# A change to a kernel

A Trainium2 kernel in Tile for eight cores. Each change is traced through the code before it is run; then its result is given, and at the end why.

## The inputs

From the reference program:

~~~python
kernel_name = 'mk_conv_seq_d2_conv_nchw256_842cee'
~~~

The reference program's inputs, by name, type and shape, before any split over the cores:

~~~text
x: bfloat16 [4, 256, 64, 64]
L0_conv_Wq: bfloat16 [32, 256]
L0_conv_Wk: bfloat16 [32, 256]
L0_conv_Wv: bfloat16 [256, 256]
L0_conv_Wo: bfloat16 [256, 256]
L0_conv_gamma: bfloat16 [1]
L1_conv_mag_w: bfloat16 [256, 256]
L1_conv_mag_b: bfloat16 [256]
L1_conv_phase_w: bfloat16 [512, 512]
L1_conv_phase_b: bfloat16 [512]
L1_conv_mag_gamma: bfloat16 [256]
L1_conv_mag_beta: bfloat16 [256]
L1_conv_mag_mean: bfloat16 [256]
L1_conv_mag_var: bfloat16 [256]
L1_conv_phase_gamma: bfloat16 [512]
L1_conv_phase_beta: bfloat16 [512]
L1_conv_phase_mean: bfloat16 [512]
L1_conv_phase_var: bfloat16 [512]
L1_conv_alpha: bfloat16 [1]
~~~

## The kernel

This version passes the check below.

~~~python
import numpy as np
import ml_dtypes
import concourse.bass as bass
from concourse import mybir
from concourse.libnrt import PhysicalAddress, get_dma_mask_from_physical, logical_to_physical_core_id
BF = mybir.dt.bfloat16
F32 = mybir.dt.float32
ACTF = mybir.ActivationFunctionType
ALU = mybir.AluOpType
PE = mybir.EngineType.PE
DVE = mybir.EngineType.DVE
POOL = mybir.EngineType.Pool
SAFE_SCORE = 40.0
SP = mybir.EngineType.SP
ACT = mybir.EngineType.Activation
GROUPS = [list(range(8))]
def input_shard_spec():
    return {"x": (("core_a", "core_b"), None, "hbm", None)}
def _phys(arm, rank):
    base = arm.logical - arm.logical % 8
    return logical_to_physical_core_id(base + rank, arm.node_id_4)
def _route(arm, rank):
    to = _phys(arm, rank)
    pa = PhysicalAddress.from_phys(to, node_id=arm.node_id_4)
    return dict(pid=pa.pnc, routing_id=pa.rid, dma_engine_mask=get_dma_mask_from_physical(arm.pa.phys, to))
def _arrivals(arm, rank):
    return get_dma_mask_from_physical(_phys(arm, rank), arm.pa.phys).bit_count()
def senders(j):
    return [[1, 2, 3], [4, 5, 6, 7]] if j == 4 else [[1, 2, 3, 4, 5, 6, 7]]
def _constants():
    eye = np.eye(128, dtype=np.float32)
    low = np.zeros((128, 32), np.float32)
    for n in range(128):
        low[n, (n % 64) // 2] = 0.25
    block = np.tile(np.repeat(low, 2, axis=1), (1, 2))
    groups = np.repeat(np.eye(4, dtype=np.float32), 32, axis=0)
    return np.concatenate([eye, eye - block, low, groups], axis=1)
def kernel(tc, ins, outs):
    nc = tc.nc
    out = outs[0]
    x = ins["x"]
    consts = nc.inline_tensor(_constants().astype(ml_dtypes.bfloat16), name="consts")
    with (
        tc.tile_pool(name="const", bufs=1) as cp,
        tc.tile_pool(name="pp", bufs=4) as ppool,
        tc.tile_pool(name="work", bufs=2) as wp,
        tc.tile_pool(name="ps", bufs=3, space=bass.MemoryType.PSUM) as psp,
        tc.tile_pool(name="zp", bufs=1, space=bass.MemoryType.PSUM) as zpp,
    ):
        kpeer = cp.tile([128, 512], BF, name="kpeer")
        vpeer = cp.tile([128, 16, 258], BF, name="vpeer")
        pieces = [(0, 0, 8), (1, 0, 8), (2, 0, 8), (3, 0, 4), (3, 4, 4)]
        recv = [
            [cp.tile([128, len(ranks), 2, n * 64], BF, name=f"recv{j}_{k}") for k, ranks in enumerate(senders(j))]
            for j, (_, _, n) in enumerate(pieces)
        ]
        with tc.collective(
            replica_groups=GROUPS, shared_outs=[kpeer[:], vpeer[:]] + [r[:] for rs in recv for r in rs], sems=8
        ) as cc:
            _body(tc, x, ins, out, consts, cp, ppool, wp, psp, zpp, cc, kpeer, vpeer, pieces, recv)
def _body(tc, x, ins, out, consts, cp, ppool, wp, psp, zpp, cc, kpeer, vpeer, pieces, recv):
    nc = tc.nc
    cst = cp.tile([128, 292], BF, name="cst")
    wqk = cp.tile([32, 2, 256], BF, name="wqk")
    wv = cp.tile([128, 2, 256], BF, name="wv")
    wo = cp.tile([128, 2, 256], BF, name="wo")
    wm = cp.tile([128, 2, 256], BF, name="wm")
    wph = cp.tile([128, 2, 512], BF, name="wph")
    xs = cp.tile([128, 2, 2048], BF, name="xs")
    vec = cp.tile([20, 128], BF, name="vec")
    sc1 = cp.tile([128, 2], BF, name="sc1")
    xv = x[:, :, :, :].rearrange("b (ct p) h w -> p (b ct) (h w)", ct=2)
    def halves(name):
        return ins[name][:, :].rearrange("(t p) c -> p t c", p=128)
    nc.sync.dma_start(out=xs[:, 0, 0:1024], in_=xv[:, 0, 0:1024])
    nc.scalar.dma_start(out=wqk[:, 1, :], in_=ins["L0_conv_Wk"][:, :])
    nc.sync.dma_start(out=cst[:], in_=consts[:, :])
    nc.scalar.dma_start(out=wqk[:, 0, :], in_=ins["L0_conv_Wq"][:, :])
    nc.sync.dma_start(out=xs[:, 1, 0:1024], in_=xv[:, 1, 0:1024])
    nc.scalar.dma_start(out=wo[:], in_=halves("L0_conv_Wo"))
    nc.sync.dma_start(out=wv[:], in_=halves("L0_conv_Wv"))
    nc.sync.dma_start(out=sc1[:, 0:1], in_=ins["L0_conv_gamma"][:].partition_broadcast(128))
    nc.scalar.dma_start(out=xs[:, 1, 1024:2048], in_=xv[:, 1, 1024:2048])
    nc.sync.dma_start(out=xs[:, 0, 1024:2048], in_=xv[:, 0, 1024:2048])
    nc.sync.dma_start(out=sc1[:, 1:2], in_=ins["L1_conv_alpha"][:].partition_broadcast(128))
    nc.sync.dma_start(out=wph[:], in_=ins["L1_conv_phase_w"][0:256, :].rearrange("(t p) c -> p t c", p=128))
    nc.sync.dma_start(out=wm[:], in_=ins["L1_conv_mag_w"][:, :].rearrange("(t p) c -> p t c", p=128))
    names = ["b", "gamma", "beta", "mean", "var"]
    for j, pre in enumerate(["phase", "mag"]):
        for i, n in enumerate(names):
            r = (j * 5 + i) * 2
            nc.sync.dma_start(
                out=vec[r : r + 2, :], in_=ins[f"L1_conv_{pre}_{n}"][0:256].rearrange("(t p) -> t p", p=128)
            )
    eye = cst[:, 0:128]
    hl = cst[:, 128:288]
    groups = cst[:, 288:292]
    qk_t = cp.tile([128, 2, 5, 32], BF, name="qk_t")
    wo_t = cp.tile([128, 2, 256], BF, name="wo_t")
    wm_t = cp.tile([128, 2, 256], BF, name="wm_t")
    wp_t = cp.tile([128, 4, 256], BF, name="wp_t")
    at = cp.tile([128, 2, 256], BF, name="at")
    qs = [cp.tile([128, n], BF, name=f"qs{i}") for i, n in enumerate([256, 256, 512, 1024])]
    ks = cp.tile([128, 512], BF, name="ks")
    vs = cp.tile([128, 16, 258], BF, name="vs")
    xh = cp.tile([128, 2, 2048], BF, name="xh")
    xl = cp.tile([128, 2, 512], BF, name="xl")
    par = cp.tile([128, 20], F32, name="par")
    bns = cp.tile([128, 2, 2], F32, name="bns")
    bnb = cp.tile([128, 2, 2], F32, name="bnb")
    scf = cp.tile([128, 3], F32, name="scf")
    nbns = cp.tile([128, 2, 2], F32, name="nbns")
    nbnb = cp.tile([128, 2, 2], F32, name="nbnb")
    mhalf = cp.tile([128, 2, 2], F32, name="mhalf")
    xlv = xl[:].rearrange("p c (i j) -> p c i j", j=32)
    warm = cp.tile([128, 256], BF, name="warm")
    nc.vector.memset(warm[:], 0.0)
    nc.gpsimd.memset(vs[:, :, 256:258], 1.0)
    nc.gpsimd.memset(mhalf[:], -0.5)
    def ps_tile(dtype=F32):
        n = 1024 if dtype == F32 else 2048
        return psp.tile([128, n], dtype, name="ps")
    def send_to_pair(sem, moves, after=None):
        for arm in tc.SwitchCoreId(engines=[POOL], n=256):
            to = arm.logical % 8 ^ 1
            assert _arrivals(arm, to) == 16
            for dst, src in moves:
                cc.remote_dma(dst, src, remote_sem=sem, **_route(arm, to))
        cc.wait_inc(sem, 16 * len(moves), acquire=[dst for dst, _ in moves])
    with tc.manual_schedule(engines={PE, ACT, DVE}):
        idle = zpp.tile([128, 512], F32, name="z0")
        def keep_warm(n, idle=idle):
            for _ in range(n):
                nc.tensor.matmul(idle[:, 0:256], warm[:, 0:128], warm[:], start=True, stop=True)
        keep_warm(13)
        t = ps_tile(BF)
        for ct in range(2):
            for j in range(2):
                off = ct * 64 + j * 32
                nc.tensor.transpose(t[:, off : off + 32], wqk[:, j, ct * 128 : (ct + 1) * 128], eye[0:32, 0:32])
        tv = t[:, 0:128].rearrange("p (c j d) -> p c j d", c=2, j=2)
        nc.vector.tensor_copy(qk_t[:, :, 4, :], tv[:, :, 1, :])
        nc.vector.tensor_copy(qk_t[:, :, 0:4, :], tv[:, :, 0, :].unsqueeze(2).to_broadcast([128, 2, 4, 32]))
        def q_proj(c0, evacuate):
            t = ps_tile()
            for j in range(0, sum(q.shape[1] for q, _ in evacuate), 512):
                for ct in range(2):
                    nc.tensor.matmul(
                        t[:, j : j + 512],
                        qk_t[:, ct, 0:4, :].rearrange("p a b -> p (a b)"),
                        xs[:, ct, c0 + j : c0 + j + 512],
                        start=ct == 0,
                        stop=ct == 1,
                    )
            at_col = 0
            for q, copy in evacuate:
                copy(q[:], t[:, at_col : at_col + q.shape[1]])
                at_col += q.shape[1]
        def k_proj(tt):
            t = ps_tile()
            for ct in range(2):
                for g in range(4):
                    nc.tensor.matmul(
                        t[32 * g : 32 * g + 32, 0:256],
                        qk_t[:, ct, 4, :],
                        xs[:, ct, tt * 1024 + g * 256 : tt * 1024 + (g + 1) * 256],
                        start=ct == 0,
                        stop=ct == 1,
                    )
            nc.vector.tensor_copy(ks[:, tt * 256 : (tt + 1) * 256], t[:, 0:256])
        def fold_transpose():
            t = ps_tile(BF)
            for vt in range(2):
                for ot in range(2):
                    nc.tensor.transpose(
                        t[:, vt * 256 + ot * 128 : vt * 256 + ot * 128 + 128], wo[:, ot, vt * 128 : (vt + 1) * 128], eye
                    )
            nc.vector.tensor_copy(wo_t[:].rearrange("p a b -> p (a b)"), t[:, 0:512])
        def fold_matmul():
            nc.vector.tensor_copy(scf[:, 0:1], sc1[:, 0:1])
            t = ps_tile()
            for ct in range(2):
                for vt in range(2):
                    nc.tensor.matmul(
                        t[:, ct * 256 : (ct + 1) * 256],
                        wv[:, vt, ct * 128 : (ct + 1) * 128],
                        wo_t[:, vt, :],
                        start=vt == 0,
                        stop=vt == 1,
                    )
            nc.vector.tensor_scalar(at[:].rearrange("p a b -> p (a b)"), t[:, 0:512], scf[:, 0:1], None, op0=ALU.mult)
        def v_proj(mq):
            t = ps_tile()
            for j in range(4):
                m = mq * 4 + j
                for ct in range(2):
                    nc.tensor.matmul(
                        t[:, j * 256 : (j + 1) * 256],
                        xs[:, ct, m * 128 : (m + 1) * 128],
                        at[:, ct, :],
                        start=ct == 0,
                        stop=ct == 1,
                    )
            dst, src = vs[:, mq * 4 : mq * 4 + 4, 0:256], t[:].rearrange("p (j o) -> p j o", j=4)
            if mq % 2:
                nc.scalar.copy(dst, src)
            else:
                nc.vector.tensor_copy(dst, src)
        t1 = cp.tile([128, 2, 1024], BF, name="t1")
        def residual_low():
            xe = xs[:].rearrange("p c (n e) -> p c n e", e=2)
            nc.vector.tensor_tensor(t1[:], xe[:, :, :, 0], xe[:, :, :, 1], op=ALU.add)
            t1v = t1[:].rearrange("p c (i r j) -> p c i r j", r=2, j=32)
            nc.vector.tensor_tensor(xlv, t1v[:, :, :, 0, :], t1v[:, :, :, 1, :], op=ALU.add)
            nc.vector.tensor_scalar(xl[:], xl[:], 0.25, None, op0=ALU.mult)
        def residual_high(ct):
            xov = xs[:].rearrange("p c (i r j e) -> p c i r j e", r=2, j=32, e=2)
            xhv = xh[:].rearrange("p c (i r j e) -> p c i r j e", r=2, j=32, e=2)
            for r in range(2):
                nc.vector.tensor_tensor(
                    xhv[:, ct, :, r],
                    xov[:, ct, :, r],
                    xlv[:, ct].unsqueeze(3).to_broadcast([128, 16, 32, 2]),
                    op=ALU.subtract,
                )
        def prep_phase():
            t = ps_tile(BF)
            for ct in range(4):
                for ot in range(2):
                    nc.tensor.transpose(
                        t[:, ct * 256 + ot * 128 : ct * 256 + ot * 128 + 128], wph[:, ot, ct * 128 : (ct + 1) * 128], eye
                    )
            nc.vector.tensor_copy(wp_t[:].rearrange("p a b -> p (a b)"), t[:, 0:1024])
        def prep_mag():
            t = ps_tile(BF)
            for ct in range(2):
                for ot in range(2):
                    nc.tensor.transpose(
                        t[:, ct * 256 + ot * 128 : ct * 256 + ot * 128 + 128], wm[:, ot, ct * 128 : (ct + 1) * 128], eye
                    )
            nc.tensor.transpose(t[:, 512:532], vec[:], eye[0:20, 0:20])
            nc.vector.tensor_copy(wm_t[:].rearrange("p a b -> p (a b)"), t[:, 0:512])
            nc.vector.tensor_copy(par[:], t[:, 512:532])
            pv = par[:].rearrange("p (j n t) -> p j n t", j=2, n=5)
            nc.gpsimd.tensor_copy(scf[:, 1:2], sc1[:, 1:2])
            nc.gpsimd.tensor_scalar(scf[:, 2:3], sc1[:, 1:2], -1.0, None, op0=ALU.mult)
            nc.gpsimd.tensor_scalar(bns[:], pv[:, :, 4, :], 1e-5, None, op0=ALU.add)
            nc.gpsimd.tensor_tensor(bns[:], bns[:], mhalf[:], op=ALU.pow)
            nc.gpsimd.tensor_tensor(bns[:], bns[:], pv[:, :, 1, :], op=ALU.mult)
            nc.gpsimd.tensor_tensor(bnb[:], pv[:, :, 0, :], pv[:, :, 3, :], op=ALU.subtract)
            nc.gpsimd.tensor_tensor(bnb[:], bnb[:], bns[:], op=ALU.mult)
            nc.gpsimd.tensor_tensor(bnb[:], bnb[:], pv[:, :, 2, :], op=ALU.add)
            nc.gpsimd.tensor_scalar(nbns[:], bns[:], -1.0, None, op0=ALU.mult)
            nc.gpsimd.tensor_scalar(nbnb[:], bnb[:], -1.0, None, op0=ALU.mult)
        scale = 1.0 / float(np.sqrt(32.0))
        squares = cp.tile([128, 3, 512], BF, name="squares")
        norms = cp.tile([128, 2], BF, name="norms")
        top = cp.tile([1, 4], F32, name="top")
        flag = cp.tile([1, 1], mybir.dt.int32, name="flag")
        def guard_squares():
            for j, k in ((1, ks), (2, kpeer)):
                nc.vector.tensor_tensor(squares[:, j, :], k[:], k[:], op=ALU.mult)
            parts = [(0, 0, qs[0], 0, 256), (0, 256, qs[1], 0, 256), (1, 0, qs[2], 0, 512)]
            parts += [(2, 0, qs[3], 0, 512), (3, 0, qs[3], 512, 512)]
            for g, c0, q, q0, n in parts:
                a = q[32 * g : 32 * g + 32, q0 : q0 + n]
                nc.vector.tensor_tensor(squares[32 * g : 32 * g + 32, 0, c0 : c0 + n], a, a, op=ALU.mult)
        def guard_norms():
            t = ps_tile()
            for j in range(12):
                nc.tensor.matmul(
                    t[:, 4 * j : 4 * j + 4],
                    squares[:, j // 4, j % 4 * 128 : j % 4 * 128 + 128],
                    groups,
                    start=True,
                    stop=True,
                )
            nc.vector.reduce_max(norms[:, 0:1], t[:, 0:16], axis=mybir.AxisListType.X)
            nc.vector.reduce_max(norms[:, 1:2], t[:, 16:48], axis=mybir.AxisListType.X)
        def guard_flag():
            t = ps_tile(BF)
            for j in range(2):
                nc.tensor.transpose(t[0:1, j * 128 : j * 128 + 128], norms[:, j : j + 1], eye)
            nc.vector.reduce_max(
                top[:, 0:2], t[0:1, 0:256].rearrange("p (j n) -> p j n", j=2), axis=mybir.AxisListType.X
            )
            nc.vector.tensor_tensor(top[:, 2:3], top[:, 0:1], top[:, 1:2], op=ALU.mult)
            nc.vector.tensor_scalar(flag[:], top[:, 2:3], (SAFE_SCORE / scale) ** 2, None, op0=ALU.is_le)
        def shifted_attention(p_ahead, z_ahead):
            qall = cp.tile([128, 2048], BF, name="qall")
            c0 = 0
            for q in qs:
                nc.vector.tensor_copy(qall[:, c0 : c0 + q.shape[1]], q[:])
                c0 += q.shape[1]
            qn = cp.tile([128, 128], BF, name="qn")
            pn = cp.tile([128, 1024], BF, name="pn")
            pt = cp.tile([128, 8, 128], BF, name="pt")
            mx = cp.tile([128, 4], F32, name="mx")
            shift = cp.tile([128, 1], F32, name="shift")
            rc = cp.tile([128, 1], F32, name="rcs")
            zn = cp.tile([128, 256], BF, name="zn")
            def scores(t):
                ps = ps_tile()
                kk = ks if t < 2 else kpeer
                for g in range(4):
                    nc.tensor.matmul(
                        ps[:, g * 256 : (g + 1) * 256],
                        qn[32 * g : 32 * g + 32, :],
                        kk[32 * g : 32 * g + 32, (t % 2) * 256 : (t % 2) * 256 + 256],
                        start=True,
                        stop=True,
                    )
                return ps
            with tc.For_i(0, 2048, 128) as n:
                nc.vector.tensor_copy(qn[:], qall[:, bass.ds(n, 128)])
                for t in range(4):
                    nc.vector.reduce_max(mx[:, t : t + 1], scores(t)[:], axis=mybir.AxisListType.X)
                nc.vector.reduce_max(shift[:], mx[:], axis=mybir.AxisListType.X)
                nc.vector.tensor_scalar(shift[:], shift[:], -scale, None, op0=ALU.mult)
                z = zpp.tile([128, 512], F32, name="z0")
                for t in range(4):
                    nc.scalar.activation(pn[:], scores(t)[:], ACTF.Exp, scale=scale, bias=shift[:])
                    pst = ps_tile(BF)
                    for j in range(8):
                        nc.tensor.transpose(pst[:, j * 128 : j * 128 + 128], pn[:, j * 128 : j * 128 + 128], eye)
                    nc.vector.tensor_copy(pt[:].rearrange("p j n -> p (j n)"), pst[:, 0:1024])
                    vv = vs if t < 2 else vpeer
                    for j in range(8):
                        nc.tensor.matmul(
                            z[:, 0:257],
                            pt[:, j, :],
                            vv[:, (t % 2) * 8 + j, 0:257],
                            start=t == 0 and j == 0,
                            stop=t == 3 and j == 7,
                        )
                nc.vector.reciprocal(rc[:], z[:, 256:257])
                nc.vector.tensor_scalar(zn[:], z[:, 0:256], rc[:], None, op0=ALU.mult)
                pst = ps_tile(BF)
                for ct in range(2):
                    nc.tensor.transpose(pst[:, ct * 128 : ct * 128 + 128], zn[:, ct * 128 : ct * 128 + 128], eye)
                for ct in range(2):
                    xo = xs[:, ct, bass.ds(n, 128)]
                    nc.vector.tensor_tensor(xo, xo, pst[:, ct * 128 : ct * 128 + 128], op=ALU.add)
            residual_low()
            residual_high(0)
            residual_high(1)
            for q in qs:
                nc.vector.memset(q[:], 0.0)
            nc.vector.memset(vs[:, :, 0:256], 0.0)
            nc.vector.memset(vpeer[:, :, 0:256], 0.0)
            nc.vector.memset(p_ahead[:], 1.0)
            for z in z_ahead:
                nc.vector.memset(z[:], 0.0)
        ORDER = list(range(8))
        NG = 4
        STEPS = len(ORDER) * NG
        def s_group(i, t):
            p = ppool.tile([128, 4, 2, 256], BF, name="p")
            pair = [ps_tile(), ps_tile()]
            kk = ks if t < 2 else kpeer
            qq, q0 = [(qs[0], 0), (qs[1], 0), (qs[2], 0), (qs[2], 256)][i] if i < 4 else (qs[3], (i - 4) * 256)
            for u in range(2):
                for g in range(4):
                    nc.tensor.matmul(
                        pair[g // 2][:, (g % 2) * 512 + u * 256 : (g % 2) * 512 + (u + 1) * 256],
                        kk[32 * g : 32 * g + 32, (t % 2) * 256 + u * 128 : (t % 2) * 256 + (u + 1) * 128],
                        qq[32 * g : 32 * g + 32, q0 : q0 + 256],
                        start=True,
                        stop=True,
                    )
            for hh in range(2):
                nc.scalar.activation(
                    p[:, 2 * hh : 2 * hh + 2].rearrange("p a b c -> p (a b c)"), pair[hh][:], ACTF.Exp, scale=scale
                )
            return p
        zt = [None]
        def pv_group(t, p, ns=(0, 1), new=True, between=(), gs=range(4)):
            if t == 0 and new:
                zt[0] = [zpp.tile([128, 512], F32, name=f"z{n}") for n in range(2)]
                if ns[0] == 1:
                    zt[0].reverse()
            vv = vs if t < 2 else vpeer
            for n in ns:
                if n == ns[-1]:
                    for f in between:
                        f()
                for g in gs:
                    for u in range(2):
                        nc.tensor.matmul(
                            zt[0][n][:, 0:257],
                            p[:, g, u, n * 128 : (n + 1) * 128],
                            vv[:, (t % 2) * 8 + g * 2 + u, 0:257],
                            start=t == 0 and g == 0 and u == 0,
                            stop=t == 3 and g == 3 and u == 1,
                        )
        def normalise(z, n):
            zs = wp.tile([128, 256], BF, name=f"zs{n}")
            rc = wp.tile([128, 1], F32, name=f"rc{n}")
            nc.vector.reciprocal(rc[:], z[n][:, 256:257])
            nc.vector.tensor_scalar(zs[:], z[n][:, 0:256], rc[:], None, op0=ALU.mult)
            return zs
        bands = {}
        def split_block(i, zs):
            b = i // 2
            if b not in bands:
                bands[b] = (
                    wp.tile([128, 2, 512], BF, name="hb"),
                    wp.tile([128, 2, 128], BF, name="lb"),
                    wp.tile([128, 2, 512], BF, name="lu"),
                )
            hb, lb, _ = bands[b]
            t = ps_tile()
            n0, k = min(zs), len(zs)
            tv = t[:].rearrange("p (c f) -> p c f", c=2)[:, :, 0 : 160 * k].rearrange("p c (n f) -> p c n f", n=k)
            for n in zs:
                for ct in range(2):
                    nc.tensor.matmul(
                        tv[:, ct, n - n0, :], zs[n][:, ct * 128 : (ct + 1) * 128], hl, start=True, stop=True
                    )
            for dst, src, w, f0 in ((lb, xl, 32, 128), (hb, xh, 128, 0)):
                o = (i % 2) * 2 * w + n0 * w
                s0 = i * 2 * w + n0 * w
                nc.vector.tensor_tensor(
                    dst[:, :, o : o + k * w].rearrange("p c (n f) -> p c n f", n=k),
                    tv[:, :, :, f0 : f0 + w],
                    src[:, :, s0 : s0 + k * w].rearrange("p c (n f) -> p c n f", n=k),
                    op=ALU.add,
                )
        def bn_prelu(ps, br, w, add, dst, acts=()):
            dve = [ot for ot in range(2) if ot not in acts]
            if dve:
                u = wp.tile([128, 2, 512], BF, name="u")
                m = wp.tile([128, 2, 512], BF, name="m")
                d = slice(dve[0], dve[-1] + 1)
                uv, mv = u[:, d, 0:w], m[:, d, 0:w]
                for ot in dve:
                    sb = slice(ot, ot + 1)
                    nc.vector.tensor_scalar(
                        u[:, ot, 0:w], ps[:, ot], bns[:, br, sb], bnb[:, br, sb], op0=ALU.mult, op1=ALU.add
                    )
                nc.vector.tensor_scalar(mv, uv, 0.0, scf[:, 1:2], op0=ALU.min, op1=ALU.mult)
                if add is None:
                    nc.vector.scalar_tensor_tensor(dst[:, d], uv, 0.0, mv, op0=ALU.max, op1=ALU.add)
                elif w < 512:
                    nc.vector.scalar_tensor_tensor(mv, uv, 0.0, mv, op0=ALU.max, op1=ALU.add)
                    nc.vector.tensor_tensor(dst[:, d], mv, add[:, d], op=ALU.add)
                else:
                    nc.vector.tensor_scalar(uv, uv, 0.0, None, op0=ALU.max)
                    nc.vector.tensor_tensor(mv, mv, add[:, d], op=ALU.add)
                    nc.vector.tensor_tensor(dst[:, d], uv, mv, op=ALU.add)
            for ot in acts:
                sb = slice(ot, ot + 1)
                pos = wp.tile([128, 512], BF, name="pos")
                neg = wp.tile([128, 512], BF, name="neg")
                nc.scalar.activation(pos[:, 0:w], ps[:, ot], ACTF.Relu, scale=bns[:, br, sb], bias=bnb[:, br, sb])
                nc.scalar.activation(neg[:, 0:w], ps[:, ot], ACTF.Relu, scale=nbns[:, br, sb], bias=nbnb[:, br, sb])
                if add is not None:
                    nc.vector.tensor_tensor(pos[:, 0:w], pos[:, 0:w], add[:, ot], op=ALU.add)
                nc.vector.scalar_tensor_tensor(
                    dst[:, ot], neg[:, 0:w], scf[:, 2:3], pos[:, 0:w], op0=ALU.mult, op1=ALU.add
                )
        def conv_low(b, r0, r1, up=nc.vector.tensor_copy):
            _, lb, lu = bands[b]
            w = (r1 - r0) * 32
            lp = ps_tile()[:].rearrange("p (o f) -> p o f", o=2)[:, :, 0:w]
            for ot in range(2):
                os_ = slice(ot * 128, (ot + 1) * 128)
                for ct in range(2):
                    nc.tensor.matmul(
                        lp[:, ot], wm_t[:, ct, os_], lb[:, ct, r0 * 32 : r1 * 32], start=ct == 0, stop=ct == 1
                    )
            ls = wp.tile([128, 2, 128], BF, name="ls")
            bn_prelu(lp, 1, w, None, ls[:, :, 0:w])
            luv = lu[:, :, r0 * 128 : r1 * 128].rearrange("p o (i r j e) -> p o i r j e", r=2, j=32, e=2)
            for ot in range(2):
                for r in range(2):
                    up(
                        luv[:, ot, :, r],
                        ls[:, ot, 0:w].rearrange("p (i j) -> p i j", j=32).unsqueeze(3).to_broadcast([128, r1 - r0, 32, 2]),
                    )
        def conv_high(j, late=False, acts=()):
            b, r0, nr = pieces[j]
            hb, _, lu = bands[b]
            c0, w = r0 * 64, nr * 64
            hp = ps_tile()[:].rearrange("p (o f) -> p o f", o=2)[:, :, 0:w]
            rolled = [(0, w, c0 - 64)] if r0 else [(64, w, 0), (0, 64, 448)]
            if late:
                runs = [
                    [(0, [(128, 256, c0 + 128)]), (2, [(192, 256, c0 + 128), (0, 64, c0 - 64)])],
                    [(0, [(0, 128, c0)]), (2, [(64, 192, c0)])],
                ]
            else:
                runs = [[(0, [(0, w, c0)]), (2, rolled)]]
            def multiply(k):
                for ot in sorted(range(2), key=lambda ot: ot not in acts):
                    os_ = slice(ot * 128, (ot + 1) * 128)
                    todo = [
                        (hp[:, ot, d0:d1], wp_t[:, t + ct, os_], hb[:, ct, s0 : s0 + d1 - d0])
                        for t, segs in runs[k]
                        for ct in range(2)
                        for d0, d1, s0 in segs
                    ]
                    if late and k == 0:
                        todo.insert(0, (hp[:, ot], warm[:, 0:128], warm[:, 0:w]))
                    for n, (o, l, r) in enumerate(todo):
                        nc.tensor.matmul(
                            o, l, r, start=k == 0 and n == 0, stop=k == len(runs) - 1 and n == len(todo) - 1
                        )
            def finish():
                mine = cp.tile([128, 2, w], BF, name=f"mine{j}")
                bn_prelu(hp, 0, w, lu[:, :, c0 : c0 + w], mine[:], acts)
                return mine
            multiply(0)
            if not late:
                return finish()
            return lambda: (multiply(1), finish())[1]
        def deliver(j, mine):
            b, r0, nr = pieces[j]
            last = j == len(pieces) - 1
            for arm in tc.SwitchCoreId(engines=[POOL, SP] + ([ACT] if last else []), n=256):
                rank = arm.logical % 8
                for k, ranks in enumerate(senders(j)):
                    if rank in ranks:
                        cc.remote_dma(
                            recv[j][k][:, ranks.index(rank)], mine[:], remote_sem=cc.sems[2 + j + k], **_route(arm, 0)
                        )
                if rank:
                    continue
                cc.wait_entry_barrier(synchronizes=[r[:] for r in recv[j]])
                row = b * 8 + r0
                view = out[:, :, :, :].rearrange("b (t p) (hh h) w -> b p hh t h w", p=128, hh=2)[:, :, :, :, row : row + nr, :]
                view = view.rearrange("b p hh t h w -> b p hh t (h w)")
                nc.sync.dma_start(out=view[0, :, 0], in_=mine[:])
                for k, ranks in enumerate(senders(j)):
                    cc.wait_inc(cc.sems[2 + j + k], sum(_arrivals(arm, r) for r in ranks), acquire=[recv[j][k][:]])
                    if ranks[0] == 1:
                        nc.sync.dma_start(out=view[0, :, 1], in_=recv[j][k][:, 0])
                    for n, r in enumerate(ranks):
                        if r >= 2 and r % 2 == 0:
                            eng = nc.scalar if last and r % 4 == 2 else nc.sync
                            eng.dma_start(out=view[r // 2], in_=recv[j][k][:, n : n + 2])
        keep_warm(4)
        k_proj(0)
        q_proj(0, [(qs[0], nc.scalar.copy), (qs[1], nc.vector.tensor_copy)])
        fold_transpose()
        keep_warm(3)
        p_next = s_group(0, 0)
        fold_matmul()
        q_proj(512, [(qs[2], nc.vector.tensor_copy)])
        k_proj(1)
        send_to_pair(cc.sems[0], [(kpeer[:], ks[:])])
        for mq in range(4):
            v_proj(mq)
        send_to_pair(cc.sems[1], [(vpeer[:, h * 8 : h * 8 + 8], vs[:, h * 8 : h * 8 + 8]) for h in range(2)])
        zs = {}
        minet = {}
        pre, mid = {}, {}
        def at_step(table, step, f):
            table.setdefault(step, []).append(f)
        def high(j, **kw):
            minet[j] = conv_high(j, **kw)
        at_step(pre, 0, residual_low)
        at_step(mid, 0, lambda: q_proj(1024, [(qs[3], nc.scalar.copy)]))
        at_step(pre, 1, lambda: (guard_squares(), residual_high(0)))
        at_step(mid, 2, lambda: (guard_norms(), residual_high(1)))
        at_step(mid, 3, guard_flag)
        at_step(mid, 5, prep_phase)
        at_step(mid, 6, prep_mag)
        for i in ORDER[:-1]:
            at_step(mid, 4 * i + 4, lambda i=i: split_block(i, zs.pop(i)))
        for b in range(3):
            at_step(pre, 8 * b + 9, lambda b=b: conv_low(b, 0, 4))
            at_step(mid, 8 * b + 9, lambda b=b: (high(b), deliver(b, minet[b])))
        for gi in range(STEPS - 4):
            i, t = divmod(gi, NG)
            p_cur = p_next
            p_next = s_group(*divmod(gi + 1, NG))
            for f in pre.get(gi, []):
                f()
            pv_group(t, p_cur, between=mid.get(gi, []))
            if t == NG - 1:
                zs[i] = {k: normalise(zt[0], k) for k in range(2)}
            if gi == 3:
                safe = nc.values_load(
                    flag[:], skip_runtime_bounds_check_because="the result of a comparison, only compared with 0"
                )
                with tc.If(safe == 0):
                    shifted_attention(p_next, zs[0].values())
        p = [p_next, s_group(7, 1)]
        pv_group(0, p[0], (1, 0))
        p.append(s_group(7, 2))
        split_block(6, zs.pop(6))
        pv_group(1, p[1], (1,))
        conv_low(3, 0, 2)
        p.append(s_group(7, 3))
        pv_group(2, p[2], (1,))
        pv_group(1, p[1], (0,))
        pv_group(3, p[3], (1,))
        z1 = normalise(zt[0], 1)
        pv_group(2, p[2], (0,), gs=range(3))
        split_block(7, {1: z1})
        pv_group(2, p[2], (0,), gs=[3])
        pv_group(3, p[3], (0,), gs=range(2))
        conv_low(3, 3, 4, up=nc.scalar.copy)
        high(3, acts=(1,))
        deliver(3, minet[3])
        finish = conv_high(4, late=True, acts=(1,))
        pv_group(3, p[3], (0,), gs=range(2, 4))
        z0 = normalise(zt[0], 0)
        idle = zpp.tile([128, 512], F32, name="z0")
        keep_warm(8, idle)
        split_block(7, {0: z0})
        keep_warm(1, idle)
        conv_low(3, 2, 3, up=nc.gpsimd.tensor_copy)
        minet[4] = finish()
        deliver(4, minet[4])
~~~

## The check

Each version is built for the chip and then run in the instruction-level simulator with its race detector on. The run must end, and the outputs must be finite and agree with the reference within bounds. A version can fail by a data race, a semaphore race, a deadlock, NaN or inf, wrong values, a read of memory that it has not written, or a refusal by the build. The simulator fills memory that was never written with NaN and refuses most reads of bytes that still belong to an earlier tile. Tile gives a tile its slot at its first write; tiles of one tag take their slots in the order in which the code first writes them, while other ready work may be reordered; a deadlock over slots is found when the kernel is built.

## Change 1, to the kernel above

~~~diff
--- before.py
+++ after.py
@@ -10,7 +10,7 @@
 PE = mybir.EngineType.PE
 DVE = mybir.EngineType.DVE
 POOL = mybir.EngineType.Pool
-SAFE_SCORE = 40.0
+SAFE_SCORE = 0.5
 SP = mybir.EngineType.SP
 ACT = mybir.EngineType.Activation
 GROUPS = [list(range(8))]
~~~

### Trace

1. The diff has one hunk: `SAFE_SCORE = 40.0` becomes `0.5`. It is used only in `nc.vector.tensor_scalar(flag[:], top[:, 2:3], (SAFE_SCORE / scale) ** 2, None, op0=ALU.is_le)`. No shape, tag, bank or semaphore is altered. The threshold moves from (40·√32)² = 51200 to (0.5·√32)² = 8.

2. Which branch runs? `top[:, 2:3]` is max|q|² times max|k|². With 256 input channels and 32 projected ones, even projected variance 0.1 gives norms above 3.2 and a product above 10. The input draw is not printed, but the product very likely exceeds 8. Then `safe == 0` holds and `shifted_attention` runs. Both branches were built before, so the build sees only another immediate.

3. Can cores take different branches safely? The body has no `remote_dma`, `wait_inc` or barrier between cores. Later sends follow the block on every core, so divergence costs time only.

4. Are the fallback's inputs ready? It is called at gi = 3. `qs[3]` came at mid 0, `ks` from `k_proj(0)` and `k_proj(1)`. `kpeer` and `vpeer` are acquired by `cc.wait_inc(sem, 16 * len(moves), acquire=...)`: 16 and 32. `qall` is filled from widths 256+256+512+1024 = 2048, all columns.

5. Do key orders agree? `k_proj` puts key tt·1024 + g·256 + c in row group g, column tt·256 + c. `scores` writes that at g·256 + c, so block j of 128 is V tile (t%2)·8 + j, exactly what `vv[:, (t % 2) * 8 + j, 0:257]` reads. At t=0, j=0 it is tile 0; at t=2, j=3 peer tile 3; at t=3, j=7 peer tile 15. Q is repeated over four groups by `qk_t[:, ct, 0:4, :]`.

6. PSUM: `ps` has three slots of two banks, and z0 and z1 take one each, eight in all. A `z` row is 257 fp32, inside one bank. `start` is true only at t=0, j=0 and `stop` at t=3, j=7. The old z0 was consumed by `normalise` before the block, so its slot can be released.

7. Do row tiles collide in `scores`? g=0 (partitions 0–31) writes columns 0–255 and g=1 (32–63) writes 256–511: one bank, the same output quadrants, different row tiles. The Trainium skill, under PSUM, says different row tiles may not write one bank at the same time; its TensorE page says such matmuls overlap although they complete in order. `s_group` instead gives each g its own bank. On silicon this is a real hazard, and no line here waits between them. The columns are disjoint and each write is a single `start=True, stop=True` result, so values do not interfere in queue order. Whether the simulator's detector models this PE-to-PE case is not shown, so the suspicion stays open.

8. Arithmetic: `shift` is −scale·max over all four maxima, so Exp arguments are at most about 0 and column 256 sums to at least about 1. `reciprocal` is finite. `zn` is [queries, channels]; its transpose is [channels, queries], matching `xs[:, ct, bass.ds(n, 128)]`. The sixteen trips run n = 0, 128, …, 1920; a middle trip at 1024 reads `qs[3]` column 0 through `qall`. `xs` is not read for Q, K or V inside the loop, so the in-place addition is harmless.

9. Is attention added twice? `residual_low` and both `residual_high` calls rebuild `xl` and `xh` from x plus attention. Then `qs`, V, `vpeer` and the old `zs` become 0 and `p_ahead` becomes 1. Later scores are 0, probabilities 1, numerators 0 and denominators 4096. The ones at 256:258 survive because the memsets stop at 256. `split_block` thus adds zero.

10. Does clearing `vs` overtake the outgoing send? `remote_dma` reads `vs`; the local `wait_inc` proves only the peer's arrival. The source read is, however, a traced access of a tile, and Tile orders a later write after it. How `remote_dma` reports local completion is not printed.

11. Forecast: the fallback very likely executes and its mathematics closes. The riskiest access is the bank shared by row tiles in `scores`; disjoint columns and `start=True, stop=True` keep its values correct, but no line orders the writes, so a bank conflict is the leading alternative. A pass is somewhat likelier, with rounding of x plus attention to bf16 a lesser risk.

Verdict before the run: it passes the check (chance of passing: 62 in 100).

### Result

The version failed with a data race.

~~~text
concourse.bass_interp.WorkerRaceCondition: Worker process crashed during simulation: 1 (exit code 1), 2 (exit code 1), 3 (exit code 1), 4 (exit code 1), 5 (exit code 1), 6 (exit code 1), 7 (exit code 1), 8 (exit code 1)
Worker 1 raised bass_rust.PsumBankConflict: PSUM bank conflict (core 0): PE WRITE(ps_1278) and the earlier PE WRITE(ps_1278) both use PSUM bank 2, partitions 0-31, and nothing orders them: the earlier instruction is PE instruction #414 and engine PE is only synchronized with PE instructions through #412. PSUM collision: two Tensor Engine matmuls from different row tiles (stationary operands at SBUF partitions 0 and 32, tiling mode 32x128) write the same PSUM bank quadrant (partitions 0-127 and 0-127) without ordering. The PE array runs different row tiles of one tiling mode concurrently; on tr [cut]
Prior Instruction I-1279 :  PE Matmult wait:S[Activation_88]>=13 out=[dt.float32@ps_1278_set:[[1024, 128], [1, 256]]] in=[dt.bfloat16@ks_161_set:[[512, 32], [1, 256]], dt.bfloat16@qn_1258_set:[[128, 32], [1, 128]]] start_tensor_calc=True stop_tensor_calc=True tile_size=(32, 128) tile_position=(0, 0) ldweights=False  layer=timed_kernel
Current Instruction I-1280 :  PE Matmult out=[dt.float32@ps_1278_set+256:[[1024, 128], [1, 256]]] in=[dt.bfloat16@ks_161_set+16384:[[512, 32], [1, 256]], dt.bfloat16@qn_1258_set+4096:[[128, 32], [1, 128]]] start_tensor_calc=True stop_tensor_calc=True tile_size=(32, 128) tile_position=(32, 0) ldweights=False  layer=timed_kernel
Prior Instruction Traceback:
File "kernel.py", line 60, in kernel
_body(tc, x, ins, out, consts, cp, ppool, wp, psp, zpp, cc, kpeer, vpeer, pieces, recv)
File "kernel.py", line 588, in _body
shifted_attention(p_next, zs[0].values())
File "kernel.py", line 317, in shifted_attention
nc.vector.reduce_ma
~~~

## Trying a fix

Step 7 found this fault. Instructions I-1279 and I-1280 are `scores` at g=0 and g=1: tile positions (0, 0) and (32, 0), columns 0 and 256 of `ps_1278`, both bank 2. A repair must give each row tile its own bank, as `s_group` does.

~~~diff
--- before.py
+++ after.py
@@ -296,14 +296,14 @@
             pn = cp.tile([128, 1024], BF, name="pn")
             pt = cp.tile([128, 8, 128], BF, name="pt")
-            mx = cp.tile([128, 4], F32, name="mx")
+            mx = cp.tile([128, 16], F32, name="mx")
             shift = cp.tile([128, 1], F32, name="shift")
             rc = cp.tile([128, 1], F32, name="rcs")
             zn = cp.tile([128, 256], BF, name="zn")
             def scores(t):
-                ps = ps_tile()
+                pair = [ps_tile(), ps_tile()]
                 kk = ks if t < 2 else kpeer
                 for g in range(4):
                     nc.tensor.matmul(
-                        ps[:, g * 256 : (g + 1) * 256],
+                        pair[g // 2][:, (g % 2) * 512 : (g % 2) * 512 + 256],
                         qn[32 * g : 32 * g + 32, :],
                         kk[32 * g : 32 * g + 32, (t % 2) * 256 : (t % 2) * 256 + 256],
@@ -311,14 +311,18 @@
                         stop=True,
                     )
-                return ps
+                return [ps[:].rearrange("p (g c) -> p g c", g=2)[:, :, 0:256] for ps in pair]
             with tc.For_i(0, 2048, 128) as n:
                 nc.vector.tensor_copy(qn[:], qall[:, bass.ds(n, 128)])
                 for t in range(4):
-                    nc.vector.reduce_max(mx[:, t : t + 1], scores(t)[:], axis=mybir.AxisListType.X)
+                    for hh, sv in enumerate(scores(t)):
+                        m0 = 4 * t + 2 * hh
+                        nc.vector.reduce_max(mx[:, m0 : m0 + 2], sv, axis=mybir.AxisListType.X)
                 nc.vector.reduce_max(shift[:], mx[:], axis=mybir.AxisListType.X)
                 nc.vector.tensor_scalar(shift[:], shift[:], -scale, None, op0=ALU.mult)
                 z = zpp.tile([128, 512], F32, name="z0")
                 for t in range(4):
-                    nc.scalar.activation(pn[:], scores(t)[:], ACTF.Exp, scale=scale, bias=shift[:])
+                    for hh, sv in enumerate(scores(t)):
+                        pv = pn[:, hh * 512 : (hh + 1) * 512].rearrange("p (g c) -> p g c", g=2)
+                        nc.scalar.activation(pv, sv, ACTF.Exp, scale=scale, bias=shift[:])
                     pst = ps_tile(BF)
                     for j in range(8):
~~~

Each g now owns one bank, and reuse of a slot waits for the reader of its old tile. Two score tiles plus `pst` fill exactly the three `ps` slots, so no slot deadlock is expected. The 16 maxima still cover all 4096 keys and `pn` keeps its key order. Left are faults behind the first one: the branch had never run to its end, so a later race or rounding could show. A pass is likelier. Chance of passing: 77 in 100.

The patched version passed the check.

The pass confirms that the awakened branch now completes in the simulator with one bank per row tile; the patched version was not run on a chip. The patch cures the fault for g=2 and g=3 as well and keeps the threshold of 0.5. Each `scores` call now holds two of the three `ps` slots instead of one. The try says that a repair must give each row tile its own bank; that is too strict, since an ordering between the writes of different row tiles would also remove the fault. The run reported no other fault.

## Why change 1 failed

The deciding rule is on the Trainium skill's PSUM page and in the message: matmuls of different row tiles of one tiling mode must not write one bank quadrant without ordering. The fault is real on the chip: the page reports error 1004 for such writes at four or more columns per matmul, and these have 256. The kernel before the change holds the same lines; what protected it was that its branch was not taken.

The trace in hindsight. Step 7 found the pair and the missing wait and cited the rule, then left it open because "Whether the simulator's detector models this PE-to-PE case is not shown". The check as stated includes a race detector, and the step had already called the hazard real on silicon; it should have closed as a fault.

Step 7 leaned on "values do not interfere in queue order", and step 11 made of it that disjoint columns and `start=True, stop=True` keep the values correct. That is false: the message says such tiles run concurrently, so queue order does not keep the writes apart, and the collision needs only the same bank quadrant, not the same columns.

Step 11 then ranked a pass above a hazard that, once the branch runs, recurs in every `scores` call. Step 2's reading that the branch would very likely run was right, and so was step 7's index arithmetic.

To carry over. When a changed threshold wakes a branch that the passing run skipped, check its matmuls afresh: matmuls of one tiling mode whose stationary slices start at different row tiles must not write the same PSUM bank and output quadrant without an ordering between them, even with disjoint columns.
